# A change to a kernel

A Trainium2 kernel in Tile. Each change is traced through the code before it is run; then its result is given, and at the end why.

## The inputs

From the reference program:

~~~python
kernel_name = 'mk_conv_attn_hybrid_d4_conv_nchw128_5daa79'
~~~

The reference program's inputs, by name, type and shape:

~~~text
x: float32 [4, 128, 48, 48]
L0_conv_ln1_g: float32 [128]
L0_conv_ln1_b: float32 [128]
L0_conv_in_proj_w: float32 [512, 128]
L0_conv_conv_w: float32 [256, 1, 3, 3]
L0_conv_conv_b: float32 [256]
L0_conv_x_proj_w: float32 [4, 40, 256]
L0_conv_dt_w: float32 [4, 256, 8]
L0_conv_dt_b: float32 [4, 256]
L0_conv_A_logs: float32 [4, 256, 16]
L0_conv_Ds: float32 [4, 256]
L0_conv_outn_g: float32 [256]
L0_conv_outn_b: float32 [256]
L0_conv_out_proj_w: float32 [128, 256]
L1_conv_w_off: float32 [27, 128, 3, 3]
L1_conv_b_off: float32 [27]
L1_conv_weight: float32 [128, 128, 3, 3]
L1_conv_gamma: float32 [128]
L1_conv_beta: float32 [128]
L1_conv_run_mean: float32 [128]
L1_conv_run_var: float32 [128]
L2_attn_tok_W: float32 [128, 128]
L2_attn_tok_b: float32 [128]
L2_attn_ln1_g: float32 [8, 128]
L2_attn_ln1_b: float32 [8, 128]
L2_attn_Wq: float32 [8, 128, 128]
L2_attn_bq: float32 [8, 128]
L2_attn_Wk: float32 [8, 128, 128]
L2_attn_bk: float32 [8, 128]
L2_attn_Wv: float32 [8, 128, 128]
L2_attn_bv: float32 [8, 128]
L2_attn_Wo: float32 [8, 128, 128]
L2_attn_bo: float32 [8, 128]
L2_attn_ln2_g: float32 [8, 128]
L2_attn_ln2_b: float32 [8, 128]
L2_attn_W1: float32 [8, 128, 512]
L2_attn_b1: float32 [8, 512]
L2_attn_W2: float32 [8, 512, 128]
L2_attn_b2: float32 [8, 128]
L2_attn_proj: float32 [8, 44, 16]
L2_attn_enc_lin_W: float32 [128, 10]
L2_attn_enc_lin_b: float32 [10]
L2_attn_dec_lin_W: float32 [10, 128]
L2_attn_dec_lin_b: float32 [128]
L2_ffn_gate_w: float32 [64, 128]
L2_ffn_gate_b: float32 [64]
L2_ffn_weight1: float32 [64, 129, 512]
L2_ffn_weight2: float32 [64, 513, 128]
L3_attn_qkv_w: float32 [384, 128]
L3_attn_qkv_b: float32 [384]
L3_attn_out_w: float32 [128, 128]
L3_attn_out_b: float32 [128]
L3_ffn_gate_w: float32 [64, 128]
L3_ffn_gate_b: float32 [64]
L3_ffn_weight1: float32 [64, 129, 512]
L3_ffn_weight2: float32 [64, 513, 128]
~~~

## The kernel

This version passes the check below. Parts that the changes do not touch are left out, as marked.

~~~python
from contextlib import ExitStack
import numpy as np
import concourse.bass as bass
import concourse.tile as tile
from concourse import mybir
from concourse.masks import make_identity
F32 = mybir.dt.float32
I32 = mybir.dt.int32
AF = mybir.ActivationFunctionType
ALU = mybir.AluOpType
AX = mybir.AxisListType
PSUM = bass.MemoryType.PSUM
DRAM = bass.MemoryType.DRAM
P = 128
NB = 4
C = 128
HW = 48
L = HW * HW
NT = L // P
BLK = 384
NBLK = L // BLK
G3 = BLK // P
DI = 256
ND = DI // P
NS = 16
NR = 8
NK = 4
CH = 768
NCH = L // CH
TAPS = 9
TW = HW + 3
TROWS = TW * TW
NOFF = 3 * TAPS
NL = 8
NH2 = 8
DH2 = 16
NF = 44
DFF = 512
LAT = 10
FCH = -(-NH2 * NF // P)
VW = DH2 + 1
EPSF = 1e-4
NE = 64
HID = 512
NHC = HID // P
TOPK = 8
EG = 4
QC = P // EG
NH3 = 4
DH3 = C // NH3
NP3 = NH3 // 2
NEG = -1.0e30
ORDERED = set(
    getattr(mybir.EngineType, e) for e in ("PE", "Activation", "DVE", "Pool")
)
class Env:
    def __init__(self, ctx, tc):
        self.tc, self.nc = tc, tc.nc
        nc = self.nc
        self.const = ctx.enter_context(tc.tile_pool(name="const", bufs=1))
        self.ident = self.const.tile([P, P], F32, name="ident")
        make_identity(nc, self.ident)
        self.ones_row = self.const.tile([1, P], F32, name="ones_row")
        nc.vector.memset(self.ones_row, 1.0)
        self.half = self.const.tile([P, NB * NT], F32, name="half")
        nc.vector.memset(self.half, -0.5)
def layer0(env, dr, io, table, offs):
    with ExitStack() as ctx:
        _layer0(ctx, env, dr, io, table, offs)
PIECES = [
    (k, c if k < 2 else NCH - 1 - c, c) for k in (0, 2, 1, 3) for c in range(NCH)
# ... lines 72 to 77 stand in the diff
def _layer0(ctx, env, dr, io, table, offs):
    nc, tc, ident = env.nc, env.tc, env.ident
    cp = ctx.enter_context(tc.tile_pool(name="l0c", bufs=1))
    wp = ctx.enter_context(tc.tile_pool(name="l0w", bufs=1))
    sp = ctx.enter_context(tc.tile_pool(name="l0s", bufs=2))
    ps = ctx.enter_context(tc.tile_pool(name="l0p", bufs=2, space=PSUM))
    pf = ctx.enter_context(tc.tile_pool(name="l0f", bufs=1, space=PSUM))
    pu = ctx.enter_context(tc.tile_pool(name="l0u", bufs=1, space=PSUM))
    py = ctx.enter_context(tc.tile_pool(name="l0y", bufs=1, space=PSUM))
    def load(name, shape):
# ... lines 88 to 94 stand in the diff
    ipT = load("l0_ipT", [P, 2 * DI])
    cw = load("l0_cw", [P, ND, TAPS])
    cb = load("l0_cb", [P, ND])
    xpT = load("l0_xpT", [P, ND, NK, NR + 2 * NS])
    dtT = load("l0_dtT", [NR, NK, DI])
    dtb = load("l0_dtb", [P, ND, NK])
    A = load("l0_Al", [P, ND, NK, NS])
    Ds = load("l0_Ds", [P, ND, NK])
    og = load("l0_og", [P, ND])
    ob = load("l0_ob", [P, ND])
    opT = load("l0_opT", [P, ND, C])
    woT = load("l1_woT", [P, TAPS, NOFF])
    bo = load("l1_bo", [NOFF, 1])
    one = cp.tile([P, 1], F32, name="one")
    nc.vector.memset(one, 1.0)
    nc.scalar.activation(A, A, AF.Exp)
    nc.vector.tensor_scalar_mul(A, A, -1.0)
    dsum = cp.tile([P, ND], F32, name="dsum")
    nc.vector.reduce_sum(dsum, Ds, axis=AX.X)
    diag = cp.tile([P, ND, TAPS, P], F32, name="diag")
    for d in range(ND):
        for t in range(TAPS):
            nc.vector.tensor_scalar_mul(diag[:, d, t, :], ident, cw[:, d, t : t + 1])
    pads = [cp.tile([P, HW + 2, HW + 2], F32, name=f"pad{d}") for d in range(ND)]
    for pad in pads:
        nc.gpsimd.memset(pad, 0.0)
# ... lines 121 to 131 stand in the diff
    b0 = py.tile([P, CT], F32, name="b0")
    def rows_of(pad, j):
        return pad[:, 1 + 8 * j : 9 + 8 * j, 1 : 1 + HW]
    def taps(pp, weights, pad, r, lo, hi):
        for t in range(lo, hi):
            nc.tensor.matmul(
                pp,
                weights[:, t, :],
                pad[:, 4 * r + t // 3 : 4 * r + t // 3 + 4, t % 3 : t % 3 + HW],
                start=t == 0,
                stop=t == TAPS - 1,
            )
    def by_row(a):
        return a.rearrange("p (r w) -> p r w", w=HW)
    def standardise(x):
        mv = sp.tile([P, G3, nc.vector.BN_AGGR_DIM], F32, name="mv")
        s6 = sp.tile([P, G3, nc.vector.BN_STATS_DIM], F32, name="s6")
        rstd = sp.tile([P, G3], F32, name="rstd")
        def first():
            for g in range(G3):
                nc.vector.bn_stats(out=s6[:, g, :], in_=x[:, g, :])
                nc.vector.bn_aggr(out=mv[:, g, :], in_=s6[:, g, :])
            nc.vector.tensor_scalar_add(rstd, mv[:, :, 1], 1e-5)
            nc.gpsimd.tensor_tensor(rstd, rstd, env.half[:, :G3], ALU.pow)
        def second():
            for g in range(G3):
                nc.vector.scalar_tensor_tensor(
                    x[:, g, :],
                    x[:, g, :],
                    mv[:, g, 0:1],
                    rstd[:, g : g + 1].to_broadcast([P, x.shape[2]]),
                    op0=ALU.subtract,
                    op1=ALU.mult,
                )
        return first, second
    class Image:
        def __init__(self, b):
            self.b = b
            self.xn = dr.tile([P, L], F32, name="xn", bufs=2)
            self.y = dr.tile([P, ND, L], F32, name="yd", bufs=2)
            self.tok = dr.tile([L, C], F32, name="tok", bufs=2)
    def before(im, j):
        cols = bass.ts(j, BLK)
        t = {}
        def fetch():
            t["xb"] = sp.tile([P, BLK], F32, name="xb")
            nc.sync.dma_start(t["xb"], io["x"][im.b][:, cols])
        def turn():
            t["pt"] = pt = psum(P, G3, C)
            for g in range(G3):
                nc.tensor.transpose(pt[:, g, :], t["xb"][:, bass.ts(g, P)], ident)
        def turned():
            t["xt"] = sp.tile([P, G3, C], F32, name="xt")
            nc.scalar.copy(t["xt"], t.pop("pt"))
            t["first"], t["second"] = standardise(t["xt"])
        def back():
            t["pt"] = pt = psum(P, BLK)
            for g in range(G3):
                nc.tensor.transpose(pt[:, bass.ts(g, P)], t["xt"][:, g, :], ident)
        def normed():
            t["xn"] = sp.tile([P, BLK], F32, name="xn")
            nc.scalar.activation(t["xn"], t.pop("pt"), AF.Identity, bias=ln_b, scale=ln_g)
            nc.sync.dma_start(im.xn[:, cols], t["xn"])
        def project(d):
            t["pp"] = psum(P, BLK)
            nc.tensor.matmul(t["pp"], ipT[:, bass.ts(d, P)], t["xn"], start=True, stop=True)
        def padded(d):
            nc.vector.tensor_copy(rows_of(pads[d], j), by_row(t.pop("pp")))
        return [
            fetch,
            turn,
            turned,
            lambda: t["first"](),
            lambda: t["second"](),
            back,
            normed,
            lambda: project(0),
            lambda: (padded(0), project(1)),
            lambda: padded(1),
        ]
    def convolve(d, r):
        t = {}
        def third(i):
            if i == 0:
                t["pp"] = psum(P, HB)
            taps(t["pp"], diag[:, d], pads[d], r, 3 * i, 3 * i + 3)
        def out():
            nc.scalar.activation(
                u_hw[:, d, bass.ts(r, HB)], t.pop("pp"), AF.Identity, bias=cb[:, d : d + 1]
            )
        return [lambda: third(0), lambda: third(1), lambda: third(2), out]
    def activate():
        for d in range(ND):
            nc.scalar.activation(u_hw[:, d, :], u_hw[:, d, :], AF.Silu)
        nc.scalar.preload_act_table_set(EXP_LN)
    def columns(d, i):
        w = slice(i * (CH // HW), (i + 1) * (CH // HW))
        nc.gpsimd.tensor_copy(
            u_wh[:, d, bass.ts(i, CH)].rearrange("p (w h) -> p w h", h=HW),
# ... lines 231 to 241 stand in the diff
        for a in lists:
            if out:
                last, head = out.pop(), a[0]
                out.append(lambda last=last, head=head: (last(), head()))
                a = a[1:]
# ... lines 247 to 253 stand in the diff
            self.im, self.k, self.c, self.ci = im, k, c, ci
            self.at = c * CH
            self.ct = 0 if k < 2 else CH - CT
            self.cv = CT if k < 2 else 0
    def prepare(x, before_it):
        k, at = x.k, x.at
        t = {}
        def u(d, lo, n):
            return (u_wh if k % 2 else u_hw)[:, d, at + lo : at + lo + n]
        def project(s):
            if s == 0:
                t["xd"] = sp.tile([NR + 2 * NS, CH], F32, name="xd", bufs=1)
            t["pp"] = pu.tile([NR + 2 * NS, BLK], F32, name="pu", tag="pu")
            for d in range(ND):
                nc.tensor.matmul(
                    t["pp"],
                    xpT[:, d, k, :],
                    u(d, s * BLK, BLK),
                    start=d == 0,
                    stop=d == ND - 1,
                )
        def projected(s):
            nc.scalar.copy(t["xd"][:, bass.ts(s, BLK)], t.pop("pp"))
            if s == CH // BLK - 1:
                x.rows = dr.tile([NS, CH], F32, name="rows", bufs=2)
                nc.sync.dma_start(x.rows, t["xd"][NR : NR + NS, :])
        def tokens():
            n = NR + 2 * NS
            t["bc"] = pu.tile([P, TPC, n], F32, name="pu", tag="pu")
            for m in range(TPC):
                nc.tensor.transpose(t["bc"][:, m, :], t["xd"][:, bass.ts(m, P)], ident[:n, :n])
        def by_token():
            x.bc = sp.tile([P, TPC, 2 * NS], F32, name="bct")
            nc.vector.tensor_copy(x.bc, t.pop("bc")[:, :, NR:])
        def raw(s, d):
            t["pp"] = pu.tile([P, BLK], F32, name="pu", tag="pu")
            nc.tensor.matmul(
                t["pp"],
                dtT[:, k, bass.ts(d, P)],
                t["xd"][:NR, bass.ts(s, BLK)],
# ... lines 294 to 296 left out
        def parts(s, d):
            if s == 0 and d == 0:
                x.delta = sp.tile([P, ND, CH], F32, name="delta")
                t["e"] = sp.tile([P, ND, CH], F32, name="e", bufs=1)
            sub = bass.ts(s, BLK)
            bias = dtb[:, d, k : k + 1]
            pp = t.pop("pp")
# ... lines 304 to 307 left out
        def rounded(d):
            if d == 0:
                x.du = sp.tile([P, ND, CH], F32, name="du")
            nc.vector.scalar_tensor_tensor(
# ... lines 312 to 314 left out
                one.to_broadcast([P, CH]),
# ... lines 316 to 326 left out
        def inputs(d):
            nc.vector.tensor_mul(x.du[:, d, :], x.delta[:, d, :], u(d, 0, CH))
        def turn():
            t["pp"] = pu.tile([P, CT // P, P], F32, name="pu", tag="pu")
# ... lines 331 to 334 left out
        def turned():
            x.duT = sp.tile([P, CT // P, P], F32, name="duT")
            nc.scalar.copy(x.duT, t.pop("pp"))
        def carry():
            x.before = before_it if x.ci else None
            if x.ci < NCH - 1:
                x.carry = sp.tile([P, ND, NS], F32, name="carry")
# ... lines 342 to 381 left out
    def row(x, n):
        x.rB = x.__dict__.get("rB", {})
        x.rB[n] = sp.tile([P, CH], F32, name="rB", bufs=3)
        nc.sync.dma_start(x.rB[n], x.rows[n : n + 1, :].to_broadcast([P, CH]))
    def decay(x, n, d):
        dA = sp.tile([P, CH], F32, name=f"dA{d}")
        x.__dict__.setdefault("dA", {})[n, d] = dA
        nc.scalar.activation(dA, x.delta[:, d, :], AF.Exp, scale=A[:, d, x.k, n : n + 1])
    def times_b(x, n, engine):
        if engine is nc.gpsimd:
            h = sp.tile([P, ND, CH], F32, name="h", bufs=HBUF)
            x.__dict__.setdefault("h", {})[n] = h
            own = slice(x.ct, x.ct + CT)
            nc.gpsimd.tensor_mul(h[:, 1, own], x.du[:, 1, own], x.rB[n][:, own])
        elif engine is nc.vector:
            own = slice(x.cv, x.cv + CH - CT)
            b = x.rB.pop(n)[:, own].unsqueeze(1).to_broadcast([P, ND, CH - CT])
            nc.vector.tensor_mul(x.h[n][:, :, own], x.du[:, :, own], b)
        else:
# ... lines 401 to 408 left out
            del x.dB[n]
    def scan(x, n, d, part=None):
        h, da = x.h[n][:, d, :], x.dA[n, d]
        b, first = h, 0.0
        if x.before is not None:
            first = x.before.carry[:, d, n : n + 1]
        if part == 0:
            own = slice(x.ct, x.ct + CT)
            h, da, b = h[:, own], da[:, own], b0
        elif part == 1:
            own = slice(x.cv, x.cv + CH - CT)
            i = CT - 1 if x.k < 2 else CH - CT
            first = h[:, i : i + 1]
            h, da = h[:, own], da[:, own]
# ... lines 423 to 426 left out
        if part != 0:
            del x.dA[n, d]
    def keep(x, n):
        if x.ci < NCH - 1:
            end = CH - 1 if x.k < 2 else 0
            nc.gpsimd.tensor_copy(x.carry[:, :, n : n + 1], x.h[n][:, :, end : end + 1])
    def turn(x, n, q):
        tt = ps.tile([P, 2, DI], F32, name="ps", tag="ps")
# ... lines 435 to 439 left out
        for m in range(2):
            hs = sp.tile([P, DI], F32, name="hs", bufs=6)
            x.__dict__.setdefault("hs", {})[n, q, m] = hs
            nc.scalar.activation(
                hs, tt[:, m, :], AF.Copy, scale=x.bc[:, 2 * q + m, NS + n : NS + n + 1]
            )
    def back(x, n, q):
        for m in range(2):
            hs = x.hs.pop((n, q, m))
            for d in range(ND):
                nc.tensor.matmul(
                    yp[:, q, (2 * d + m) * P : (2 * d + m + 1) * P],
                    hs[:, bass.ts(d, P)],
                    ident,
                    is_transpose=True,
                    start=n == 0 and m == 0 and d == 0,
                    stop=n == NS - 1 and m == 1 and d == ND - 1,
                )
        if q == TPC // 2 - 1:
            del x.h[n]
    def take(x, q):
        if q == 0:
            x.ys = sp.tile([P, ND, CH], F32, name="ys", bufs=1)
        nc.scalar.copy(
            x.ys[:, :, q * 2 * P : (q + 1) * 2 * P],
            yp[:, q, :].rearrange("p (d f) -> p d f", d=ND),
        )
    def collect(x, d):
        src = x.ys[:, d, :]
        if x.k % 2:
            w0 = x.c * (CH // HW)
            dst = y[:, d, :].rearrange("p (h w) -> p w h", w=HW)
            dst = dst[:, w0 : w0 + CH // HW, :]
            src = src.rearrange("p (w h) -> p w h", h=HW)
        else:
            dst = y[:, d, x.at : x.at + CH]
        if x.k == 0:
            nc.vector.scalar_tensor_tensor(
                dst,
                u_hw[:, d, x.at : x.at + CH],
                dsum[:, d : d + 1],
                src,
                op0=ALU.mult,
                op1=ALU.add,
            )
        else:
            nc.vector.tensor_add(dst, dst, src)
        if (x.k, x.c, x.ci) == PIECES[-1] and d == ND - 1:
            nc.sync.dma_start(x.im.y, y)
    def after(im, j):
# ... lines 490 to 500 stand in the diff
            for g in range(g0, g1):
                for d in range(ND):
                    nc.tensor.transpose(
                        pt[:, g - g0, bass.ts(d, P)], t["yb"][:, d, bass.ts(g, P)], ident
                    )
        def turned(g0, g1):
            if g0 == 0:
                t["yt"] = sp.tile([P, G3, DI], F32, name="yt", bufs=1)
            nc.scalar.copy(t["yt"][:, g0:g1, :], t.pop("pt"))
            if g1 == G3:
                t["first"], t["second"] = standardise(t["yt"])
        def back_y(d):
            t["pt"] = pt = psum(P, BLK)
            for g in range(G3):
# ... lines 515 to 521 stand in the diff
                AF.Identity,
                bias=ob[:, d : d + 1],
                scale=og[:, d : d + 1],
            )
        def gate(d):
            t["pz"] = psum(P, BLK)
            nc.tensor.matmul(
                t["pz"],
                ipT[:, DI + d * P : DI + (d + 1) * P],
                t["xn"],
                start=True,
                stop=True,
# ... lines 534 to 540 stand in the diff
            nc.scalar.preload_act_table_set(EXP_LN)
        def gated():
            nc.vector.tensor_mul(t["yn"], t["yn"], t["z"])
        def project():
            t["po"] = psum(P, BLK)
            for d in range(ND):
                nc.tensor.matmul(
                    t["po"], opT[:, d, :], t["yn"][:, d, :], start=d == 0, stop=d == ND - 1
                )
        def added():
            nc.vector.tensor_add(t["xb"], t["xb"], t.pop("po"))
            nc.gpsimd.tensor_copy(rows_of(pads[0], j), by_row(t["xb"]))
        def to_table():
            t["pt"] = pt = psum(P, G3, P)
            for g in range(G3):
                nc.tensor.transpose(pt[:, g, :], t["xb"][:, bass.ts(g, P)], ident)
        def out():
            xt = sp.tile([P, G3, C], F32, name="xt")
            nc.scalar.copy(xt, t.pop("pt"))
            nc.sync.dma_start(im.tok[cols, :].rearrange("(g p) c -> p g c", p=P), xt)
            if j == NBLK - 1:
                tb = table[im.b * TROWS : (im.b + 1) * TROWS, :].rearrange(
                    "(y x) (q c) -> y x q c", x=TW, c=C
                )
                for q in range(4):
                    y0, x0 = 2 - q // 2, 2 - q % 2
                    nc.sync.dma_start(
                        tb[y0 : y0 + HW, x0 : x0 + HW, q, :],
                        im.tok.rearrange("(y x) c -> y x c", x=HW),
                    )
        return [
            fetch,
            lambda: turn_y(0, 2),
            lambda: (turned(0, 2), turn_y(2, 3)),
            lambda: turned(2, 3),
            lambda: t["first"](),
            lambda: t["second"](),
            lambda: back_y(0),
            lambda: (normed(0), back_y(1)),
            lambda: normed(1),
            lambda: gate(0),
            lambda: (gate_out(0), gate(1)),
            lambda: gate_out(1),
            silu,
            gated,
            project,
            added,
            to_table,
            out,
# ... lines 590 to 608 stand in the diff
                )
        def out():
            ft = sp.tile([P, G3, NOFF], F32, name="ft")
            nc.vector.tensor_copy(ft, t.pop("pt"))
            i0 = im.b * NT + j * G3
            nc.sync.dma_start(offs[:, i0 : i0 + G3, :], ft)
        return [
            lambda: third(0, 0),
            lambda: third(0, 1),
            lambda: third(0, 2),
            lambda: (rows(0), third(1, 0)),
            lambda: third(1, 1),
            lambda: third(1, 2),
            lambda: rows(1),
            turn,
# ... lines 624 to 629 stand in the diff
    images = [Image(b) for b in range(NB)]
    pieces = [Piece(images[b], *p) for b in range(NB) for p in PIECES]
    def step_of(g):
        return (pieces[g // NS], g % NS) if 0 <= g < len(pieces) * NS else None
    def do(part, g, *rest):
        if step_of(g):
            part(*step_of(g), *rest)
    class Lane:
        def __init__(self, items, places):
            self.items, self.places, self.at, self.done = items, places, 0, 0
        def go(self):
            self.at += 1
            while self.done * self.places < len(self.items) * min(self.at, self.places):
# ... lines 643 to 649 stand in the diff
        for g in range(2):
            do(spread, g)
        do(times_b, 0, nc.gpsimd)
        do(times_b, 0, nc.vector)
        do(times_b, 0, nc.tensor)
        for d in range(ND):
            do(decay, 0, d)
        lanes = {}
        def fill():
            for lane in lanes.values():
                lane.go()
        for g in range(len(pieces) * NS + 2):
            i, n = divmod(g, NS)
            b, p = divmod(i, NPI)
# ... lines 664 to 670 stand in the diff
                    items.insert(q * (gap + 1), c)
                lanes["image"] = Lane(items, 3 * (5 * NS - 5))
            if (p, n) == (5, 0) and b + 1 < NB:
                lanes["image"] = Lane(pre(images[b + 1]), 3 * 6 * NS)
            ended = pieces[i - 1] if n == 1 and 0 < i <= len(pieces) else None
            ending = pieces[i - 1] if n == 0 and i else None
            do(row, g + 3)
            do(scan, g, 0, 0)
            do(keep, g - 1)
            do(times_b, g + 1, nc.gpsimd)
            do(spread, g + 2)
            do(scan, g, 0, 1)
            do(decay, g + 1, 0)
            do(turn, g - 1, 0)
            do(turn, g - 1, 1)
            do(back, g - 2, 2)
            if ended:
                take(ended, 2)
            do(turn, g - 1, 2)
            do(back, g - 1, 0)
            if ending:
                take(ending, 0)
            fill()
            do(back, g - 1, 1)
            if ending:
                take(ending, 1)
            do(decay, g + 1, 1)
            do(times_b, g + 1, nc.tensor)
            fill()
            fill()
            if n in (3, 4) and 0 < i < len(pieces):
                collect(pieces[i - 1], n - 3)
            do(times_b, g + 1, nc.vector)
# ... lines 704 to 709 stand in the diff
    with ExitStack() as ctx:
        _layer1(ctx, env, io, table, offs, T)
def _layer1(ctx, env, io, table, offs, T):
    nc, tc, ident = env.nc, env.tc, env.ident
    cp = ctx.enter_context(tc.tile_pool(name="l1c", bufs=1))
    sp = ctx.enter_context(tc.tile_pool(name="l1s", bufs=2))
    ps = ctx.enter_context(tc.tile_pool(name="l1p", bufs=3, space=PSUM))
    po = ctx.enter_context(tc.tile_pool(name="l1o", bufs=2, space=PSUM))
    grid = cp.tile([P, 2, NT, TAPS], F32, name="grid")
    nc.sync.dma_start(grid, io["l1_grid"])
    w = cp.tile([P, TAPS, C], F32, name="w")
    nc.sync.dma_start(w, io["l1_w"])
    def row(name):
        t = cp.tile([P, C], F32, name=name)
        nc.scalar.dma_start(t, io[name].to_broadcast([P, C]))
        return t
    scale, shift, mean, var = (row("l1_" + n) for n in ("gamma", "beta", "mean", "var"))
    nc.vector.tensor_scalar_add(var, var, 1e-5)
    nc.scalar.sqrt(var, var)
    nc.vector.reciprocal(var, var)
    nc.vector.tensor_mul(scale, scale, var)
    nc.vector.tensor_mul(mean, mean, scale)
    nc.vector.tensor_sub(shift, shift, mean)
    for t in range(TAPS):
        nc.vector.tensor_mul(w[:, t, :], w[:, t, :], scale)
    for b in range(NB):
        o = sp.tile([P, NT, NOFF], F32, name="o")
        nc.sync.dma_start(o, offs[:, b * NT : (b + 1) * NT, :])
        pos = sp.tile([P, 2, NT, TAPS], F32, name="pos")
        for a in range(2):
            nc.vector.tensor_add(pos[:, a], o[:, :, a * TAPS : (a + 1) * TAPS], grid[:, a])
        nc.vector.tensor_scalar(pos, pos, -2.0, float(HW), op0=ALU.max, op1=ALU.min)
        ti = sp.tile([P, 2, NT, TAPS], I32, name="ti")
        nc.vector.tensor_copy(ti, pos)
        fl = sp.tile([P, 2, NT, TAPS], F32, name="fl")
        nc.vector.tensor_copy(fl, ti)
        gt = sp.tile([P, 2, NT, TAPS], F32, name="gt")
        nc.vector.tensor_tensor(gt, fl, pos, ALU.is_gt)
        nc.vector.tensor_sub(fl, fl, gt)
        far = sp.tile([P, 2, NT, TAPS], F32, name="far")
        nc.vector.tensor_sub(far, pos, fl)
# ... lines 751 to 768 left out
        for i in range(NT):
            sT = sp.tile([P, TAPS, P], F32, name="sT")
            for t0 in range(0, TAPS, 3):
                pt = ps.tile([P, 3, P], F32, name="pt")
# ... lines 773 to 797 left out
def moments(env, pool, src):
    nc = env.nc
    n = src.shape[1]
# ... lines 801 to 809 left out
def normed_T(env, sp, ps, src, mean, rstd, i0, out, scale=1.0, bias=None):
    nc = env.nc
    xn = sp.tile([P, G3, C], F32, name="xn", tag="xn")
    for g in range(G3):
        i = i0 + g
        nc.vector.tensor_scalar(
            xn[:, g, :],
# ... lines 817 to 822 left out
    pt = ps.tile([P, BLK], F32, name="pt", tag="ps")
    for g in range(G3):
        nc.tensor.transpose(pt[:, bass.ts(g, P)], xn[:, g, :], env.ident)
# ... lines 826 to 828 left out
        nc.scalar.activation(out, pt, AF.Identity, bias=bias, scale=scale)
# ... lines 830 to 832 left out
NBL = NB * NBLK
# ... lines 834 to 838 left out
def _layer2(ctx, env, io, T):
    nc, tc, ident, ones = env.nc, env.tc, env.ident, env.ones_row
    cp = ctx.enter_context(tc.tile_pool(name="l2c", bufs=1))
    wp = ctx.enter_context(tc.tile_pool(name="l2w", bufs=2))
    bp = ctx.enter_context(tc.tile_pool(name="l2b", bufs=3))
    sp = ctx.enter_context(tc.tile_pool(name="l2s", bufs=2))
    dr = ctx.enter_context(tc.tile_pool(name="l2d", bufs=1, space=DRAM))
    ps = ctx.enter_context(tc.tile_pool(name="l2p", bufs=7, space=PSUM))
    pcp = ctx.enter_context(tc.tile_pool(name="l2pc", bufs=1, space=PSUM))
    def load(name, shape):
        t = cp.tile(shape, F32, name=name, bufs=1)
        nc.sync.dma_start(t, io[name])
        return t
    def psum(*shape):
        return ps.tile(list(shape), F32, name="psum", tag="ps")
    cols = load("l2_cols", [P, NL, NCOL])
    cos = load("l2_cos", [P, L])
    sin = load("l2_sin", [P, L])
    sq_sum = load("l2_sqsum", [P, NH2])
    own = load("l2_own", [P, FCH, NH2, VW])
# ... lines 859 to 862 left out
    dec_b = cp.tile([P, 1, C], F32, name="dec_b")
    nc.sync.dma_start(dec_b[:, 0, :], io["l2_dec_b"].to_broadcast([P, C]))
    tok_w = load("l2_tok_w", [P, C])
    tok_b = cp.tile([P, 1, C], F32, name="tok_b")
    nc.sync.dma_start(tok_b[:, 0, :], io["l2_tok_b"].to_broadcast([P, C]))
    full = cp.tile([P, P], F32, name="full")
    nc.vector.memset(full, EPSF)
    ones8 = cp.tile([NH2, P], F32, name="ones8")
    nc.vector.memset(ones8, 1.0)
    e_bufs = [cp.tile([P, FCH * P], F32, name=f"e{n}") for n in range(G3)]
# ... lines 873 to 895 left out
    def normed(st, b, j, engine, name):
        mv, rstd = st
        xn = sp.tile([P, G3, C], F32, name=name, bufs=1)
        for g in range(G3):
            i = j * G3 + g
            engine.tensor_scalar(
                xn[:, g, :],
# ... lines 903 to 908 left out
        return xn
    def transposed(xn, pt):
        for g in range(G3):
            nc.tensor.transpose(pt[:, bass.ts(g, P)], xn[:, g, :], ident)
# ... lines 913 to 916 left out
    for b in range(NB):
        first = stats()
        for j in range(NBLK):
# ... lines 920 to 922 left out
        st1.append(stats())
        for j in range(NBLK):
# ... lines 925 to 934 left out
    def weights(i):
        def weight(name, shape):
            t = wp.tile(shape, F32, name=name)
# ... lines 938 to 946 left out
    def prepare(w):
        nc.gpsimd.tensor_scalar_mul(w["proj"], w["proj"], DH2**-0.25)
        w["wv17"] = wp.tile([P, NH2, VW], F32, name="wv17")
        nc.gpsimd.memset(w["wv17"], 0.0)
        nc.gpsimd.tensor_copy(
            w["wv17"][:, :, :DH2], w["wv"].rearrange("p (h d) -> p h d", d=DH2)
        )
        rows = w["rows"]
        pb = psum(1, C)
        nc.tensor.matmul(pb, w["col"](BV), w["wo"], start=True, stop=True)
        nc.vector.tensor_add(rows[:, 0, :], rows[:, 0, :], pb)
        pb = psum(P, 2, C)
        nc.tensor.matmul(pb, ones, rows.rearrange("p r c -> p (r c)"), start=True, stop=True)
        w["bias"] = wp.tile([P, 2, C], F32, name="bias")
        nc.scalar.copy(w["bias"], pb)
# ... lines 962 to 977 left out
    class Layer:
        def __init__(self, i, first):
# ... lines 980 to 983 left out
            self.after = [stats() for b in range(NB)]
            self.image = [{} for b in range(NB)]
            self.block = {}
    def block(y, n):
        b, j = divmod(n, NBLK)
        return y.block.setdefault(n, {}), y.image[b], b, j
    def k0(y, n):
        t, s, b, j = block(y, n)
        t["xn"] = normed(y.first[b], b, j, nc.gpsimd, "kn")
        biased(y.w, 0, b, j)
    def k1(y, n):
        t, s, b, j = block(y, n)
        col = y.w["col"]
        if j % (NBLK // 2) == 0:
            s.setdefault("dk", []).append(bp.tile([P, NT // 2, NH2 * NF], F32, name="dk"))
            s.setdefault("v", []).append(bp.tile([P, NT // 2, NH2, VW], F32, name="v"))
        if j == 0:
            s["kmax"] = sp.tile([P, NT, NH2], F32, name="kmax")
            s["xs"] = sp.tile([P, NBLK], F32, name="xs")
        pt = psum(P, BLK)
        transposed(t["xn"], pt)
# ... lines 1005 to 1017 left out
    def k3(y, n):
        t, s, b, j = block(y, n)
        t0 = j * G3 % (NT // 2)
        dk, v = s["dk"][2 * j // NBLK], s["v"][2 * j // NBLK]
# ... lines 1022 to 1044 left out
    def largest_keys(s):
# ... lines 1046 to 1049 left out
        def tokens():
# ... lines 1051 to 1053 left out
            s["xb"] = sp.tile([P, P], F32, name="xb")
            nc.vector.tensor_scalar_mul(s["xb"], full, xs)
# ... lines 1056 to 1075 left out
    def context(y, s, c):
        n = chunk(c).stop - chunk(c).start
        out = s["pc"][:n, c, :]
        nc.tensor.matmul(
            out, s["xb"][:, :n], y.w["wv17"].rearrange("p h d -> p (h d)"), start=True, stop=False
# ... lines 1081 to 1090 left out
        nc.vector.tensor_mul(s["kv"][:n, c, :], out, own[:n, c].rearrange("p h d -> p (h d)"))
    def q0(y, n):
        t, s, b, j = block(y, n)
        col = y.w["col"]
        t["q"], t["qsq"] = rotated(y.w, "wq", col(BQ), col(BQS), t.pop("xT"), j)
# ... lines 1096 to 1113 left out
    def q2(y, n):
        t, s, b, j = block(y, n)
        t["eT"] = []
        for g in range(G3):
# ... lines 1118 to 1122 left out
            t["eT"].append(eT)
# ... lines 1124 to 1153 left out
        pp = psum(P, G3, C)
# ... lines 1155 to 1170 left out
        pt = psum(P, BLK)
# ... lines 1172 to 1181 left out
    def f3(y, n):
        t, s, b, j = block(y, n)
        pp = psum(P, G3, C)
# ... lines 1185 to 1194 left out
        if not y.latent:
            measure(y.after[b], b, j)
    def f4(y, n):
        t, s, b, j = block(y, n)
        if not y.latent:
            finish(y.after[b], j * G3, (j + 1) * G3)
# ... lines 1201 to 1204 left out
        pt = psum(P, BLK)
# ... lines 1206 to 1216 left out
    def m2(y, n):
# ... lines 1218 to 1220 left out
        pp = psum(P, G3, C)
# ... lines 1222 to 1224 left out
        measure(y.after[b], b, j)
    def m3(y, n):
# ... lines 1227 to 1229 left out
        finish(y.after[b], j * G3, (j + 1) * G3)
    layers = {0: Layer(0, st1)}
    prepare(layers[0].w)
# ... lines 1233 to 1236 left out
    pieces = []
    def whole(y, n):
        if n % NBLK == NBLK - 1:
            s = y.image[n // NBLK]
            pieces.extend(largest_keys(s))
            pieces.extend(lambda hd=hd: key_exp(s, hd) for hd in range(NH2))
            pieces.extend(lambda c=c: context(y, s, c) for c in range(FCH))
    def some(count):
        for _ in range(count):
            if pieces:
                pieces.pop(0)()
    with tc.manual_schedule(engines=ORDERED):
        for slot in range(-1, NL * NBL + FLAG + 3):
            i, n = divmod(slot, NBL)
            if i + 1 < NL and n == FLAG + 4:
                layers[i + 1] = Layer(i + 1, layers[i].after)
            if i + 1 < NL and n == NBL - 3:
                prepare(layers[i + 1].w)
# ... lines 1255 to 1280 left out
    for b in range(NB):
        for j in range(NBLK):
# ... lines 1283 to 1287 left out
def experts(env, io, pre, T, out=None):
    with ExitStack() as ctx:
        _experts(ctx, env, io, pre, T, out)
def _experts(ctx, env, io, pre, T, final):
    nc, tc, ident = env.nc, env.tc, env.ident
    cp = ctx.enter_context(tc.tile_pool(name=pre + "c", bufs=1))
    wp = ctx.enter_context(tc.tile_pool(name=pre + "w", bufs=4))
    sp = ctx.enter_context(tc.tile_pool(name=pre + "s", bufs=2))
    ps = ctx.enter_context(tc.tile_pool(name=pre + "p", bufs=8, space=PSUM))
    w1_io, w2_io = io[pre + "w1"], io[pre + "w2"]
    npair = NB // 2
    def psum(*shape):
        return ps.tile(list(shape), F32, name="psum", tag="ps")
    gate_w = cp.tile([P, NE], F32, name="gate_w")
    nc.sync.dma_start(gate_w, io[pre + "gate_w"])
    gate_b = cp.tile([P, 1], F32, name="gate_b")
    for r in range(2):
        nc.sync.dma_start(gate_b[r * NE : (r + 1) * NE, :], io[pre + "gate_b"])
    b1 = cp.tile([NE, HID], F32, name="b1")
    nc.scalar.dma_start(b1, w1_io[:, C, :])
    b2 = cp.tile([NE, C], F32, name="b2")
    nc.scalar.dma_start(b2, w2_io[:, HID, :])
    xh = cp.tile([P, NB * NT, C], F32, name="xh")
    G = cp.tile([P, npair, L], F32, name="G")
    for b in range(NB):
# ... lines 1313 to 1317 left out
        for j in range(NBLK):
# ... lines 1319 to 1336 left out
    pooled = cp.tile([P, NE, QC], F32, name="pooled")
    nc.gpsimd.memset(pooled, 0.0)
    for q in range(npair):
# ... lines 1340 to 1349 left out
        rest = sp.tile([P, L], F32, name="rest", bufs=1)
# ... lines 1351 to 1353 left out
        for j in range(NBLK):
# ... lines 1355 to 1370 left out
    oT = cp.tile([P, NB, NE], F32, name="oT")
    for e0 in range(0, NE, EG):
# ... lines 1373 to 1387 left out
        for g in range(EG):
            own = ident[:NE, e0 + g : e0 + g + 1].to_broadcast([NE, QC])
            nc.tensor.matmul(ph[g * QC : (g + 1) * QC, :], own, b1, start=False, stop=True)
        h = sp.tile([P, P, NHC], F32, name="h")
        nc.scalar.activation(h.rearrange("p f c -> p (f c)"), ph, AF.Gelu)
        pt = psum(P, NHC, P)
# ... lines 1394 to 1407 left out
        for g in range(EG):
            own = ident[:NE, e0 + g : e0 + g + 1].to_broadcast([NE, QC])
            nc.tensor.matmul(po[g * QC : (g + 1) * QC, :], own, b2, start=False, stop=True)
        o4 = sp.tile([P, C], F32, name="o4")
        nc.scalar.copy(o4, po)
        pt = psum(P, EG, QC)
# ... lines 1414 to 1417 left out
    for q in range(npair):
        pt = psum(P, C)
# ... lines 1420 to 1422 left out
        for r in range(2):
            half = slice(r * NE, (r + 1) * NE)
            b = 2 * q + r
            for j in range(NBLK):
# ... lines 1427 to 1462 left out
def _layer3(ctx, env, io, T):
    nc, tc, ident = env.nc, env.tc, env.ident
    cp = ctx.enter_context(tc.tile_pool(name="l3c", bufs=1))
    bp = ctx.enter_context(tc.tile_pool(name="l3b", bufs=2))
    sp = ctx.enter_context(tc.tile_pool(name="l3s", bufs=2))
    ps = ctx.enter_context(tc.tile_pool(name="l3p", bufs=1, space=PSUM))
# ... lines 1469 to 1471 left out
    def load(name, shape):
        t = cp.tile(shape, F32, name=name)
        nc.sync.dma_start(t, io[name])
        return t
    def psum(*shape):
        return ps.tile(list(shape), F32, name="ps", tag="ps")
# ... lines 1478 to 1484 left out
    spread = [cp.tile([P, G3, P], F32, name=f"spread{i}") for i in range(NP3)]
    values = [cp.tile([P, NT, NH3, 2 * DH3], F32, name=f"v{i}") for i in range(2)]
# ... lines 1487 to 1491 left out
    def normed(im):
        t = {}
        def some(g0):
            if g0 == 0:
# ... lines 1496 to 1498 left out
                im.q = bp.tile([P, NP3, L], F32, name="q")
                im.k = bp.tile([P, NP3, L], F32, name="k")
# ... lines 1501 to 1507 left out
    def prepare(im, j):
        at = bass.ts(j, BLK)
        t = {}
        def norm():
            t["xn"] = sp.tile([P, G3, C], F32, name="xn")
            for g in range(G3):
                i = j * G3 + g
                nc.vector.tensor_scalar(
                    t["xn"][:, g, :],
# ... lines 1517 to 1522 left out
        def turn():
            pt = psum(P, BLK)
            for g in range(G3):
                nc.tensor.transpose(pt[:, bass.ts(g, P)], t["xn"][:, g, :], ident)
# ... lines 1527 to 1557 left out
    def largest(im, j, p):
        neg = spread[p]
        t = {}
        def part(i, s):
# ... lines 1562 to 1575 left out
            if end == n:
                own = sc[:, :, n - P - at : n - at]
                nc.vector.tensor_add(own, own, later.unsqueeze(1).to_broadcast([P, 2, P]))
# ... lines 1579 to 1608 left out
    def scores(x, t):
# ... lines 1610 to 1623 left out
        if t >= x.j * G3:
            own = pT[:, :, g0 * P : (g0 + 1) * P]
            nc.gpsimd.affine_select(
                out=own,
                in_=own,
# ... lines 1629 to 1635 left out
    def weighed(x, t):
# ... lines 1637 to 1640 left out
        pT = x.pT.pop(t)
# ... lines 1642 to 1680 left out
    images = [Image(b) for b in range(NB)]
    blocks = [Block(im, j, p) for im in images for j in range(NBLK) for p in range(NP3)]
    def preparation(im):
        return normed(im) + [s for j in range(NBLK) for s in prepare(im, j)]
# ... lines 1685 to 1687 left out
    with tc.manual_schedule(engines=ORDERED):
# ... lines 1689 to 1691 left out
        run(normed(images[0]) + prepare(images[0], 0))
        parts, take = largest(images[0], 0, 0)
        run(parts + [take])
        others = [s for j in range(1, NBLK) for s in prepare(images[0], j)]
        waiting, done, doing = [], [], []
        for i, x in enumerate(blocks):
            n = x.last + 1
            if x.j == 0 and x.p == 0 and x.im.b + 1 < NB:
                others += preparation(images[x.im.b + 1])
            following = blocks[i + 1] if i + 1 < len(blocks) else None
            parts, take = largest(following.im, following.j, following.p) if following else ([], None)
            if following and following.im is x.im and x.im.b == 0:
                need = (NBLK - 1 - following.j) * (2 + 2 * NP3 + 1)
                need += 0 if x.im.b + 1 == NB else len(preparation(images[1]))
                while len(others) > need:
                    others.pop(0)()
            total = len(parts)
            for t in range(n):
                scores(x, t)
                while parts and (total - len(parts)) * max(n - 1, 1) < total * (t + 1):
                    parts.pop(0)()
                if doing:
                    doing.pop(0)()
                if others and (t % 2 == 0 or n < 7):
                    others.pop(0)()
                waiting.append((x, t))
                if len(waiting) > UNIT_LAG:
                    y, s = waiting.pop(0)
# ... lines 1720 to 1733 left out
def program(tc, io, out):
    with ExitStack() as ctx:
        env = Env(ctx, tc)
        nc = tc.nc
        with ExitStack() as conv:
            dr = conv.enter_context(tc.tile_pool(name="dr", bufs=1, space=DRAM))
            table = dr.tile([NB * TROWS, 4 * C], F32, name="table")
            offs = dr.tile([P, NB * NT, NOFF], F32, name="offs")
# ... lines 1742 to 1749 left out
def positions(dim):
# ... lines 1751 to 1753 left out
    s = np.arange(L, dtype=np.float32)[:, None] * inv[None, :].astype(np.float32)
    return np.sin(s), np.cos(s)
def constants():
    n, c = np.arange(L), np.arange(C)
# ... lines 1758 to 1763 left out
    own = np.zeros((FCH * P, NH2, VW), np.float32)
    for h in range(NH2):
        own[h * NF : (h + 1) * NF, h] = 1.0
    eps = np.zeros((NH2, VW), np.float32)
    eps[:, DH2] = L * EPSF
    return {
# ... lines 1770 to 1776 left out
        "l2_own": own.reshape(FCH, P, NH2, VW).transpose(1, 0, 2, 3),
# ... lines 1778 to 1780 left out
def layout(i):
    def chunks(a):
        a = a.reshape(a.shape[:-1] + (ND, P))
        return a.transpose((a.ndim - 1, a.ndim - 2) + tuple(range(a.ndim - 2)))
    def swapped(a):
        return a.reshape(a.shape[:-1] + (C // 2, 2))[..., ::-1].reshape(a.shape)
    l0 = {k[8:]: v for k, v in i.items() if k.startswith("L0_conv_")}
    l1 = {k[8:]: v for k, v in i.items() if k.startswith("L1_conv_")}
    l2 = {k[8:]: v for k, v in i.items() if k.startswith("L2_attn_")}
    l3 = {k[8:]: v for k, v in i.items() if k.startswith("L3_attn_")}
    perm = [*range(0, 2 * TAPS, 2), *range(1, 2 * TAPS, 2), *range(2 * TAPS, NOFF)]
# ... lines 1792 to 1804 left out
    o = {
        "x": i["x"].reshape(NB, C, L),
# ... lines 1807 to 1814 left out
        "l0_Al": l0["A_logs"].reshape(NK, ND, P, NS).transpose(2, 1, 0, 3),
# ... lines 1816 to 1819 left out
        "l1_woT": l1["w_off"].reshape(NOFF, C, TAPS)[perm].transpose(1, 2, 0),
# ... lines 1821 to 1848 left out
    for pre, name in (("f2_", "L2_ffn_"), ("f3_", "L3_ffn_")):
        o[pre + "gate_w"] = i[name + "gate_w"].T
        o[pre + "gate_b"] = i[name + "gate_b"][:, None]
        o[pre + "w1"] = i[name + "weight1"]
        o[pre + "w2"] = i[name + "weight2"]
    return o
def kernel(**inputs):
    from concourse import bacc
    from concourse.bass_utils import run_bass_kernel_spmd
    arrays = {**layout({k: np.asarray(v) for k, v in inputs.items()}), **constants()}
    arrays = {k: np.ascontiguousarray(v) for k, v in arrays.items()}
    nc = bacc.Bacc("TRN2", target_bir_lowering=False, num_devices=1)
    io = {
        k: nc.dram_tensor(k, v.shape, mybir.dt.from_np(v.dtype), kind="ExternalInput").ap()
        for k, v in arrays.items()
    }
    out = nc.dram_tensor("out", (NB, C, L), F32, kind="ExternalOutput").ap()
# ... lines 1866 to 1869 left out
~~~

## The check

Each version is built for the chip and then run in the instruction-level simulator with its race detector on. The run must end, and the outputs must be finite and agree with the reference within bounds. A version can fail by a data race, a semaphore race, a deadlock, NaN or inf, wrong values, a read of memory that it has not written, or a refusal by the build. The simulator fills memory that was never written with NaN and refuses most reads of bytes that still belong to an earlier tile. Tile gives a tile its slot at its first write; tiles of one tag take their slots in the order in which the code first writes them, while other ready work may be reordered; a deadlock over slots is found when the kernel is built. The race detector takes semaphore waits and drains, with what follows from them, as order. Queue order serves between TensorE's matmuls and transposes, except in the row-tile case below; on another engine it does not order a compute instruction's write after an earlier compute instruction's read, whatever the distance. It also counts as data races, when nothing orders them, two engines on one PSUM bank and 32-partition quadrant, reads included; two matmuls from different row tiles of one tiling mode into one bank and quadrant; and two Pool instructions in which different Q7 cores both read or both write the same 16 partitions, the cores being counted from each operand's start partition. A wait on an engine's compute instruction covers its earlier compute instructions. Most reads of SBUF or PSUM bytes last written under another tensor's name are refused, padding included.

## Change 1, to the kernel above

~~~diff
--- before.py
+++ after.py
@@ -72,6 +72,7 @@
 ]
 NPI = len(PIECES)
 TPC = CH // P
+ZW = 256
 CT = 512
 HBUF = 3
 HB = BLK // 2
@@ -88,7 +89,12 @@
         t = cp.tile(shape, F32, name=name)
         nc.sync.dma_start(t, io[name])
         return t
+    banks = []
     def psum(*shape):
+        if banks:
+            banks.append(banks.pop(0))
+            pool, name = banks[-1]
+            return pool.tile(list(shape), F32, name=name, tag=name)
         return pf.tile(list(shape), F32, name="pf", tag="pf")
     ln_g = load("l0_ln_g", [P, 1])
     ln_b = load("l0_ln_b", [P, 1])
@@ -121,11 +127,11 @@
     u_hw = wp.tile([P, ND, L], F32, name="u_hw")
     u_wh = wp.tile([P, ND, L], F32, name="u_wh")
     y = wp.tile([P, ND, L], F32, name="y")
-    zero = y.rearrange("p d f -> p (d f)")
+    zero = cp.tile([P, ZW], F32, name="zero")
     nc.gpsimd.memset(zero, 0.0)
     flat = table.rearrange("r c -> (r c)").rearrange("(p f) -> p f", p=P)
-    for i in range(0, flat.shape[1], ND * L):
-        w = min(ND * L, flat.shape[1] - i)
+    def clear(i):
+        w = min(ZW, flat.shape[1] - i)
         nc.sync.dma_start(flat[:, i : i + w], zero[:, :w])
     pair = ND * 2 * P
     yp = py.tile([P, TPC // 2, pair], F32, name="yp")
@@ -231,11 +237,12 @@
             u_hw[:, d, :].rearrange("p (h w) -> p w h", w=HW)[:, w, :],
         )
     def merged(lists, lag):
+        starts = lag if isinstance(lag, list) else [i * lag for i in range(len(lists))]
         out = []
-        for t in range(max(i * lag + len(a) for i, a in enumerate(lists))):
-            for i, a in enumerate(lists):
-                if 0 <= t - i * lag < len(a):
-                    out.append(a[t - i * lag])
+        for t in range(max(i + len(a) for i, a in zip(starts, lists))):
+            for i, a in zip(starts, lists):
+                if 0 <= t - i < len(a):
+                    out.append(a[t - i])
         return out
     def chained(lists):
         out = []
@@ -247,7 +254,7 @@
             out += a
         return out
     def pre(im):
-        items = merged([before(im, j) for j in range(NBLK)], 10)
+        items = merged([before(im, j) for j in range(NBLK)], 3 if banks else 10)
         return items + chained([convolve(d, r) for r in range(L // HB) for d in range(ND)]) + [activate]
     class Piece:
         def __init__(self, im, k, c, ci):
@@ -490,11 +497,16 @@
         cols = bass.ts(j, BLK)
         t = {}
         def fetch():
-            t["yb"] = sp.tile([P, ND, BLK], F32, name="yb", bufs=1)
+            if banks:
+                t["yb"] = sp.tile([P, ND, CH], F32, name="h", bufs=HBUF)[:, :, :BLK]
+                t["xn"] = sp.tile([P, CH], F32, name="dA0")[:, :BLK]
+                t["xb"] = sp.tile([P, CH], F32, name="rB", bufs=3)[:, :BLK]
+            else:
+                t["yb"] = sp.tile([P, ND, BLK], F32, name="yb", bufs=1)
+                t["xn"] = sp.tile([P, BLK], F32, name="xn")
+                t["xb"] = sp.tile([P, BLK], F32, name="xb")
             nc.sync.dma_start(t["yb"], im.y[:, :, cols])
-            t["xn"] = sp.tile([P, BLK], F32, name="xn")
             nc.sync.dma_start(t["xn"], im.xn[:, cols])
-            t["xb"] = sp.tile([P, BLK], F32, name="xb")
             nc.sync.dma_start(t["xb"], io["x"][im.b][:, cols])
         def turn_y(g0, g1):
             t["pt"] = pt = psum(P, g1 - g0, DI)
@@ -515,7 +527,11 @@
                 nc.tensor.transpose(pt[:, bass.ts(g, P)], t["yt"][:, g, bass.ts(d, P)], ident)
         def normed(d):
             if d == 0:
-                t["yn"] = sp.tile([P, ND, BLK], F32, name="yn", bufs=1)
+                if banks:
+                    t["yn"] = sp.tile([P, CH], F32, name="dA1")
+                    t["yn"] = t["yn"].rearrange("p (d f) -> p d f", d=ND)
+                else:
+                    t["yn"] = sp.tile([P, ND, BLK], F32, name="yn", bufs=1)
             nc.scalar.activation(
                 t["yn"][:, d, :],
                 t.pop("pt"),
@@ -534,7 +550,7 @@
             )
         def gate_out(d):
             if d == 0:
-                t["z"] = sp.tile([P, ND, BLK], F32, name="yt", bufs=1)
+                t["z"] = sp.tile([P, ND, BLK], F32, name="yb" if banks else "yt", bufs=1)
             nc.scalar.copy(t["z"][:, d, :], t.pop("pz"))
         def silu():
             nc.scalar.activation(t["z"], t["z"], AF.Silu)
@@ -590,19 +606,25 @@
         ]
     def offsets(im, j):
         t = {}
+        def own(*shape):
+            return pu.tile(list(shape), F32, name="pu", tag="pu") if banks else psum(*shape)
         def third(i, n):
             if n == 0:
-                t["pp"] = psum(NOFF, HB)
+                t["pp"] = own(NOFF, HB)
             taps(t["pp"], woT, pads[0], 2 * j + i, 3 * n, 3 * n + 3)
         def rows(i):
             if i == 0:
-                t["fo"] = sp.tile([P, G3, DI], F32, name="yt", bufs=1)
-                t["fo"] = t["fo"].rearrange("p g c -> p (g c)")[:NOFF, :BLK]
+                if banks:
+                    t["fo"] = sp.tile([NR + 2 * NS, CH], F32, name="xd", bufs=1)
+                else:
+                    t["fo"] = sp.tile([P, G3, DI], F32, name="yt", bufs=1)
+                    t["fo"] = t["fo"].rearrange("p g c -> p (g c)")
+                t["fo"] = t["fo"][:NOFF, :BLK]
             nc.scalar.activation(
                 t["fo"][:, bass.ts(i, HB)], t.pop("pp"), AF.Identity, bias=bo
             )
         def turn():
-            t["pt"] = pt = psum(P, G3, NOFF)
+            t["pt"] = pt = own(P, G3, NOFF)
             for g in range(G3):
                 nc.tensor.transpose(
                     pt[:, g, :], t["fo"][:, bass.ts(g, P)], ident[:NOFF, :NOFF]
@@ -624,6 +646,11 @@
             out,
         ]
     def post(im):
+        if banks:
+            lists = [f(im, j) for f in (after, offsets) for j in range(NBLK)]
+            starts = [6 * j for j in range(NBLK)]
+            starts += [9 * j + 23 for j in range(NBLK)]
+            return merged(lists, starts)
         return merged([after(im, j) for j in range(NBLK)], 18) + chained(
             [offsets(im, j) for j in range(NBLK)]
         )
@@ -643,7 +670,12 @@
                 self.items[self.done]()
                 self.done += 1
     with tc.manual_schedule(engines=ORDERED):
-        for s in pre(images[0]) + prepare(pieces[0], None):
+        free = [(pf, "pf"), (ps, "ps"), (ps, "ps")]
+        banks += free
+        for s in pre(images[0]):
+            s()
+        del banks[:]
+        for s in prepare(pieces[0], None):
             s()
         for g in range(3):
             do(row, g)
@@ -664,7 +696,10 @@
             if n == 0 and i + 1 < len(pieces):
                 lanes["next"] = Lane(prepare(pieces[i + 1], pieces[i]), 3 * (NS - 3))
             if (p, n) == (0, 5) and b < NB:
-                items = post(images[b - 1]) if b else []
+                if b:
+                    items = post(images[b - 1])
+                else:
+                    items = [lambda i=i: clear(i) for i in range(0, flat.shape[1], ZW)]
                 cols = [lambda d=d, j=j: columns(d, j) for j in range(NCH) for d in range(ND)]
                 gap = len(items) // len(cols)
                 for q, c in enumerate(cols):
@@ -704,6 +739,7 @@
             do(scan, g, 1)
         for d in range(ND):
             collect(pieces[-1], d)
+        banks += free
         for s in post(images[-1]):
             s()
 def layer1(env, io, table, offs, T):
~~~

### Trace

1. Hunks in order.
- `ZW = 256`: new constant.
- `banks` and `psum`: while `banks` is filled, PSUM tiles rotate over tags "ps", "ps", "pf".
- `zero`: its own `[P, 256]` tile in `cp` instead of a view of `y`; the table zeroing becomes `clear(i)`.
- `merged`: accepts a list of starts.
- `pre`: lag 3 for image 0.
- `after.fetch`: with `banks`, yb/xn/xb take tags "h" (HBUF=3), "dA0" (2), "rB" (3).
- `normed`: yn takes "dA1" (2). `gate_out`: z takes "yb" (1).
- `offsets`: PSUM from "pu" (1); fo takes "xd" (1).
- `post`: merged with starts 6j for `after`, 9j+23 for `offsets`.
- Schedule: `banks` on for `pre(images[0])` and the last `post`; the `clear` items go into the "image" lane at b=0.

2. Does anything read `y` unwritten now that its memset is gone? `collect` with `x.k == 0` writes `dst` from `u_hw`, `dsum` and `src` only. PIECES puts k=0, c=0..2 first, covering 3×768 = 2304 = L for both d. The adding branch starts at k=2. Every byte is written before the first read.

3. `clear`: TROWS = 2601; 4×2601×512/128 = 41616 columns, so 163 clears, the last with w = 41616 − 41472 = 144. With 6 `cols`, gap = 27, and inserts land at 0, 28, …, 140, inside the list. The lane has 225 places at 3 fills per step from g=5 and ends at g=79, before it is replaced at g=80. The first `out` into `table` belongs to `post(images[0])` at b=1, later in program order on a tracked DRAM tile. The extra SBUF is 1 KiB per partition; the total cannot be formed from the printed lines.

4. Engines in ORDERED are taken to run in program order under `manual_schedule`; the builder's lines are not printed. A slot wait is then harmless when the slot's previous reader precedes the new write in the item list.

5. `pre`, lag 3, block j item i at t = 3j+i; within one t the older block comes first. Allocation number a gets ps, ps, pf for a mod 3 = 1, 2, 0, so each allocation is counted as the reuse of allocation a−3, whichever of the two ps slots it takes (ps order a=1,2,4,5: 4 is counted against 1, 5 against 2). Every reuse can therefore be counted against a−3: once that tile has been read, a slot of the tag is free. Allocations: turn (t+1, read t+2), back (5, read 6), project 0 (7, read 8), project 1 (8, read 9). Times: t1 B0; t4 B1; t5 B0; t7 B0, B2; t8 B0, B1; t10 B1, B3; t11 B1, B2. At t10 the first allocation reuses B2's t7 tile, read at t8; the second reuses B0's t8 tile, read at t9. At t11 the first reuses B1's t8 tile, read at t9; the second reuses B1's t10 tile, read by `padded(0)` earlier at t11. Each reuse follows its read.
SBUF with bufs=2 gives a reuse distance of 6: xb lives 0–1, xt 2–5, xn 6–8, mv/rstd 3–4. All are shorter than 6. `convolve` chains `out` before the next head.

6. `post`, `after` items: fetch 0, turn_y 1, 2, turned 2, 3, first 4, second 5, back_y 6, 7, normed 7, 8, gate 9, 10, gate_out 10, 11, silu 12, gated 13, project 14, added 15, to_table 16, out 17; period 6.
- yb ("h", 3 slots): 0–2. Closed.
- xn ("dA0", 2 slots): written 0, last read 10, reused at 12.
- xb ("rB", 3 slots): written 0, last read 16, reused at 18.
- yt (1 slot): written 2, last read 7, next write at 8. fo and z have left this tag.
- yn ("dA1", 2 slots): 7–14, reused at 19. `[P, 768]` as `[P, 2, 384]` matches BLK.
- z ("yb", 1 slot): written 10, last read 13, next at 16; shape equals the old yb.
- xt: 17 only.
Each view is read only in the columns its DMA or activation wrote.

7. PSUM rotation in `post`: allocation offsets 1, 2, 6, 7, 9, 10, 14, 16, each read one step later. In steady state, per t mod 6: 0: {6}; 1: {7, 1}; 2: {14, 2}; 3: {9}; 4: {16, 10}; 5: none, older block first. Sequence: A6, A7, B1, Z14, B2, A9, Z16, A10. Z14 reuses A6, read at mod 1. B2 reuses A7, read by `normed(1)` at mod 2 in block A, which precedes B. A9 reuses B1, read at mod 2. Z16 reuses Z14, read at mod 3. A10 reuses B2, read at mod 3. The next A6 reuses A9, the next A7 reuses Z16, the next B1 reuses A10, all read by mod 5. No cycle forms. `[P, 2, 256]` fp32 is 2 KiB, one bank. `offsets` stays out of the rotation through `own`.

8. Does `offsets(j)` read `pads[0]` rows before `added` refreshes them? The pad holds stale data, so an early read would give wrong values silently. `third(i, n)` uses r = 2j+i and reads rows 4r + t//3 up to 4r + t//3 + 3. Block j writes rows 1+8j..8+8j at t = 6j+15. For i=0 the rows are 8j..8j+5: blocks j−1 and j, read from 9j+23 ≥ 6j+15. For i=1 the rows are 8j+4..8j+9; row 8j+9 belongs to block j+1, written at 6j+21, and is read only at n=2, t = 9j+28. For j=0 that is 21 against 28; j=2, 33 against 46; j=4, 45 against 64; j=5 reads row 49, the zero border. The write always comes first. `pre(images[3])` ran in the lane at b=2, so no `padded` overwrites the pad afterwards.

9. "pu" with one slot: `offsets` has 8 printed items plus `out`; the tail of the list is in the diff context as `out,` then `]`, giving 9 items, equal to the period. third(0,0) at 0 is read by `rows(0)` at 3 before third(1,0) allocates; `rows(1)` at 6 frees it for `turn` at 7; `out` at 8 reads before the next block starts at 9. Sizes `[27, 192]` and `[128, 3, 27]` fit a bank. fo in "xd": `[40, 768]` sliced to `[27, 384]`, written at 3 and 6, read at 7, next written at 12. Starting at partition 0, it is a legal ScalarE output and transpose input.

10. Are borrowed tags free at the final `post`? The last "h" tiles are read by `turn` at g−1 and the loop runs to len+1; the last rB, dA and xd readers all sit in the main loop. "ps" tiles from `turn` are read at once by the `hs` activations. All precede `post` in program order. Fetch DMAs are outside ORDERED but wait on slot release: the fetch at t=12 waits for gate at t=10, and nothing before t=10 needs that fetch. `banks` is tested when the closures run; it stays filled through the final loop and is empty for `prepare(pieces[0])` and all lanes.

11. PSUM bank conflicts: live tiles sit in separate banks and Tile serialises same-bank pairs of two engines within a tile. The Trainium skill, "PSUM — Partial Sum Buffer", states that a first matmul clears the written bits over its whole bank; each group here owns its tile from start to stop, even with other blocks interleaved, and `taps` on "pu" has that bank alone. No new Pool instruction pairs appear: the `zero` memset precedes the same code as before.

12. No fault was found. The riskiest new access is the read of pad row 8j+9 by `offsets`, closed by `starts += [9 * j + 23 ...]` against `added` at 6j+21; next is the three-bank rotation, closed in steps 5 and 7. The open points are the 1 KiB of SBUF, whose margin is unseen, and the unprinted builder ordering. The forecast is a pass.

Verdict before the run: it passes the check (chance of passing: 82 in 100).

### Result

The version passed the check. It also gave the right result on a Trainium2 chip.

## Why change 1 passed

A near version deadlocked:

~~~text
DeadlockException: Deadlock detected!
Tile pu_51740 (needed by I-51741, InstMatmult from kernel.py::515) is waiting for a slot of tag 'pu' (without tag= or offset=, a tile's tag is its name) of pool 'l0u' (bufs=1); all of that tag's slots are held by pu_51710.
If the tiles on a line above must be live at the same time, raise bufs= for their tag or give some of them another tag.
  line 1901, in kernel: with tile.TileContext(nc) as tc:
~~~

From that version to this one:

~~~diff
--- before.py
+++ after.py
@@ -607,7 +607,9 @@
     def offsets(im, j):
         t = {}
+        def own(*shape):
+            return pu.tile(list(shape), F32, name="pu", tag="pu") if banks else psum(*shape)
         def third(i, n):
             if n == 0:
-                t["pp"] = psum(NOFF, HB)
+                t["pp"] = own(NOFF, HB)
             taps(t["pp"], woT, pads[0], 2 * j + i, 3 * n, 3 * n + 3)
         def rows(i):
@@ -623,5 +625,5 @@
             )
         def turn():
-            t["pt"] = pt = psum(P, G3, NOFF)
+            t["pt"] = pt = own(P, G3, NOFF)
             for g in range(G3):
                 nc.tensor.transpose(
@@ -648,6 +650,5 @@
             lists = [f(im, j) for f in (after, offsets) for j in range(NBLK)]
             starts = [6 * j for j in range(NBLK)]
-            starts += [6 * min(j + 1, NBLK - 1) + 17 for j in range(NBLK)]
-            starts[-1] += 6
+            starts += [9 * j + 23 for j in range(NBLK)]
             return merged(lists, starts)
         return merged([after(im, j) for j in range(NBLK)], 18) + chained(
@@ -670,5 +671,5 @@
                 self.done += 1
     with tc.manual_schedule(engines=ORDERED):
-        free = [(pf, "pf"), (ps, "ps"), (pu, "pu"), (ps, "ps")]
+        free = [(pf, "pf"), (ps, "ps"), (ps, "ps")]
         banks += free
         for s in pre(images[0]):
~~~

The tightest place is the PSUM rotation in the last `post`, where `after` and `offsets` interleave under `manual_schedule`. A tag reuse is safe when the previous tile's reader comes earlier in the item list. It deadlocks when the holder still has work queued on the same engine behind the write that waits for its slot.

In the near version `offsets` drew from `psum`, and "pu" (pool `l0u`, bufs=1) was one of four rotation entries. The tile of `third` stays open across three items and is read by `rows` at the fourth, three steps after allocation, while `after` allocates 8 tiles every 6 steps. With `offsets` adding its own, four allocations can pass inside that lifetime and the rotation returns to the held slot. The message fits: pu_51740 waits while pu_51710 holds the only slot. Counting allocations from 0 in item order names both tiles. "pu" falls on numbers 2 mod 4. Number 34 is the tile of `third(0, 0)` of offsets block 1 at t = 29, and number 38 is `turn_y(0, 2)` of `after` block 5 at t = 31, whose transpose is line 515. That transpose stands on TensorE ahead of `third(0, 2)`, which the holder needs before `rows(0)` can read it. The build produced no program.

Here `own` gives `offsets` the tag "pu" alone, and `free = [(pf, "pf"), (ps, "ps"), (ps, "ps")]` keeps it out of the rotation. `starts += [9 * j + 23 for j in range(NBLK)]` runs the offsets blocks one after another, so each "pu" tile is read before the next is written. In the last `post` the rotation keeps only tiles read one step later.

The trace in hindsight. The forecast was right. Steps 7 and 9 decided it: rotation tiles are read before their reuse three allocations later, and "pu" serves `offsets` alone with period 9.

Step 11 is false in "No new Pool instruction pairs appear": the last `post`, which alternated the Pool `ALU.pow` and the `added` copy at lag 18, now opens with two pow in a row (t = 4, 10) and closes with two copies in a row (t = 39, 45). All their operands start at partition 0. The run shows no race there.

Steps 4 and 10 rested on unprinted builder order and left-out readers. The result settles those and the 1 KiB SBUF margin.

To carry over. When item lists are interleaved on manually ordered engines and share PSUM tags by rotation, count for each tile the allocations between its first write and its last read against the rotation length. A tile held over several items, such as a tap accumulation, is the one to test first.
